# A change to a kernel

A Trainium2 kernel in raw Bass. Each change is traced through the code before it is run; then its result is given, and at the end why.

## The inputs

The reference program's inputs, by name, type and shape:

~~~text
L0_attn_x: float32 [2, 512, 512]
L0_attn_Wq: float32 [512, 512]
L0_attn_Wk: float32 [512, 128]
L0_attn_Wv: float32 [512, 128]
L0_attn_Wo: float32 [512, 512]
L0_ffn_w1q: float32 [1376, 128]
L0_ffn_a1: float32 [2, 512]
L0_ffn_b1: float32 [1376, 2]
L0_ffn_w3q: float32 [1376, 128]
L0_ffn_a3: float32 [2, 512]
L0_ffn_b3: float32 [1376, 2]
L0_ffn_w2q: float32 [512, 344]
L0_ffn_a2: float32 [2, 1376]
L0_ffn_b2: float32 [512, 2]
L1_attn_wq: float32 [512, 4096]
L1_attn_wk: float32 [512, 1024]
L1_attn_wv: float32 [512, 1024]
L1_attn_wo: float32 [4096, 512]
L1_ffn_w_gate_up: float32 [2752, 512]
L1_ffn_w_down: float32 [512, 1376]
~~~

## The kernel

This version passes the check below. Parts that the changes do not touch are left out, as marked.

~~~python
from contextlib import ExitStack
import concourse.bass as bass
from concourse import mybir
F32 = mybir.dt.float32
F32R = mybir.dt.float32r
BF16 = mybir.dt.bfloat16
ALU = mybir.AluOpType
ACT = mybir.ActivationFunctionType
AX_X = mybir.AxisListType.X
P = 128
B, T, D = 2, 512, 512
KT = D // P
NT = B * T // P
QT = T // P
# ... lines 15 to 28 left out
    def __init__(self, nc, m, ctx, name, banks, folded=False, fresh=False, stats=False, first=0, count=NT, ring=RING,
                 row=None, turns=None, wrap=NT, to=None, parted=None):
        sb = lambda n, shape: ctx.enter_context(nc.sbuf_tensor(f"{name}_{n}", shape, F32))
        sem = lambda n: m.once(nc.alloc_semaphore(f"{name}_{n}"))
        self.nc, self.m, self.folded, self.fresh = nc, m, folded, fresh
        self.first, self.count, self.ring, self.wrap = first, count, ring, wrap
        self.parted = parted or [range(first, first + count)]
        self.h_hi, self.h_lo = to or (m.h_hi, m.h_lo)
# ... lines 37 to 40 left out
        self.bank = turns or banks[0:ring]
# ... lines 42 to 46 left out
        self.stats, self.steps = stats or fresh, 0
        self.moments = 3 if self.stats else 2
        self.turned, self.hi_done, self.lo_done = sem("turned"), sem("hi_done"), sem("lo_done")
# ... lines 50 to 55 left out
        tiles = self.parted[part]
# ... lines 57 to 60 left out
    def variances(self, dve, part=0):
        nc, m = self.nc, self.m
        tiles = self.parted[part]
# ... lines 64 to 74 left out
    def inverses(self, dve, part=0):
        nc = self.nc
        ve, sd, y0, y1, y2, rstd = (self.mine(x, part) for x in (self.ve, self.sd, self.y0, self.y1, self.y2, self.rstd))
        dve.wait_ge(self.root, part + 1)
        self.link(dve, nc.vector.reciprocal(y0, sd))
        self.link(dve, nc.vector.tensor_tensor(y1, y0, y0, ALU.mult))
        self.link(dve, nc.vector.tensor_tensor(y2, y1, ve, ALU.mult))
        self.link(dve, nc.vector.tensor_scalar(y1, y2, -0.5, 1.5, ALU.mult, ALU.add))
        self.link(dve, nc.vector.tensor_tensor(rstd, y0, y1, ALU.mult))
# ... lines 84 to 86 left out
        at = (self.first + t) % self.wrap
        return slice(at * P, (at + 1) * P)
    def parts(self, dve):
        self.scales(dve)
        self.rows(dve, 0)
        self.rows(dve, 1)
        for t in range(self.count):
            if t + 2 < self.count:
                self.rows(dve, t + 2)
            self.low(dve, t)
# ... lines 97 to 110 left out
    def low(self, dve, t):
        nc, m = self.nc, self.m
        dve.wait_ge(self.hi_done, t + 1)
        nc.vector.tensor_tensor(self.h_lo[:, :, self.tokens(t)],
                                self.bank[t % len(self.bank)][:, :].rearrange("p (k n) -> p k n", k=KT),
                                self.h_hi[:, :, self.tokens(t)].bitcast(F32), ALU.subtract).then_inc(self.lo_done, 1)
        if self.folded:
            dve.wait_ge(self.f_hi_done, t + 1)
            nc.vector.tensor_tensor(m.f_lo[:, self.tokens(t)], self.fbank[t % self.ring][:, 0:P],
                                    m.f_hi[:, self.tokens(t)].bitcast(F32), ALU.subtract).then_inc(self.lo_done, 1)
    def roots(self, act, part=0):
        act.wait_ge(self.chain, self.moments + part * (self.moments + self.INVERSES))
        self.nc.scalar.activation(self.mine(self.sd, part), self.mine(self.ve, part), ACT.Sqrt).then_inc(self.root, 1)
    def high(self, act, t):
        nc, m = self.nc, self.m
        act.wait_ge(self.turned, t + 1)
        nc.scalar.activation(self.h_hi[:, :, self.tokens(t)],
                             self.bank[t % len(self.bank)][:, :].rearrange("p (k n) -> p k n", k=KT), ACT.Copy).then_inc(self.hi_done, 1)
        if self.folded:
            nc.scalar.activation(m.f_hi[:, self.tokens(t)], self.fbank[t % self.ring][:, 0:P],
                                 ACT.Copy).then_inc(self.f_hi_done, 1)
# ... lines 132 to 145 left out
    def wait(self, pe, tiles):
        pe.wait_ge(self.lo_done, self.per_tile * tiles)
NRAW = 6
# ... lines 149 to 166 left out
def load_feed_forward_piece(sp, m, inp, s, p):
    at, w = FF_TILES[s % len(FF_TILES)]
    if p == 2:
        src = inp["L1_down_t"][at:at + w, :]
    else:
        src = inp["L1_gate_up_t"].rearrange("(k p) n -> p k n", p=P)[:, :, FF * p + at:FF * p + at + w]
    sp.dma_start(feed_forward_piece(m.raw, s, p), src).then_inc(m.loaded[(3 * s + p) % NRAW], 16)
# ... lines 174 to 182 left out
    S_BANKS = [1, 2, 4, 4]
# ... lines 184 to 193 left out
        sb = lambda n, shape, dt=F32: ctx.enter_context(nc.sbuf_tensor(f"a1_{n}", shape, dt))
        ps = lambda n: ctx.enter_context(nc.psum_tensor(f"a1_{n}", [P, 512], F32))
        sem = lambda n: ctx.enter_context(nc.semaphore(f"a1_{n}"))
        next_w = [x.rearrange("p (r n) -> p r n", r=NRAW) for x in m.w_split]
        w_hi, w_lo = (x.rearrange("p (c k n) -> p c k n", c=NC, k=KT) for x in m.w_split)
# ... lines 199 to 206 left out
        nmax, rsum, rinv = sb("nmax", [P, 2, HPG]), sb("rsum", [P, 2, HPG]), sb("rinv", [P, 2, HPG])
        score = [ps(f"score{k}") for k in range(NS)]
        ring = [ps("ring0"), ps("ring1")]
        xo = [ps("xo0"), ps("xo1")]
        cbank = ps("cbank")
        done = 0 if fresh else QT
        ln = LayerNorm(nc, m, ctx, "n2", score, fresh=fresh, stats=True, first=done, count=NT - done, row=prob[1])
# ... lines 214 to 217 left out
        maxed, inverted, normed, ring_read, c_ready, rotated, v_ready, added = (
            sem(n) for n in ("maxed", "inverted", "normed", "ring_read", "c_ready", "rotated", "v_ready", "added"))
# ... lines 220 to 222 left out
        w_hi_done, w_ready = m.w1_hi_done, m.w1_ready
        split = 0 if fresh else AHEAD
        def products(u, c):
            if u == 0 and c % 3 == 2:
                return spare[:, 0:T], spare[:, T:2 * T]
            k = c % 3 if u == 0 else c % 2
            return rot_a[:, k, :], rot_b[:, k, :]
        def piece(g, k):
            return k % NRAW_A, m.loaded[k % NRAW_A], 16 * (10 // NRAW_A * g + k // NRAW_A + 1)
# ... lines 232 to 270 left out
            def three(out, l_hi, l_lo, r_hi, r_lo, start, stop):
                nc.tensor.matmul(out, l_hi, r_hi, start=start, stop=False)
                nc.tensor.matmul(out, l_hi, r_lo, start=False, stop=False)
                return nc.tensor.matmul(out, l_lo, r_hi, start=False, stop=stop)
# ... lines 275 to 469 left out
            def low(u, i, j):
                n = J_ALL * u + J_CUM[i] + j
                dve.wait_ge(pt_hi_done, n + 1)
                nc.vector.tensor_tensor(pt_lo[:, n % NPT, :], ring[n % 2][:, :],
                                        pt_hi[:, n % NPT, :].bitcast(F32), ALU.subtract).then_inc(ring_read, 1)
# ... lines 475 to 616 left out
            def high(u, i, j):
                n = J_ALL * u + J_CUM[i] + j
                act.wait_ge(turned, n + 1)
                if n >= NPT:
                    act.wait_ge(pt_used, n - NPT + 1)
                nc.scalar.activation(pt_hi[:, n % NPT, :], ring[n % 2][:, :], ACT.Copy).then_inc(pt_hi_done, 1)
# ... lines 623 to 639 left out
            def weights_high(g, c):
                slot, landed, count = piece(g, c)
                act.wait_ge(landed, count)
                if g >= 1:
                    act.wait_ge(x_made, NC * (2 * g - 1) + c + 1)
                nc.scalar.activation(w_hi[:, c, :, :], m.raw[:, slot, :].rearrange("p (k n) -> p k n", k=KT),
                                     ACT.Copy).then_inc(w_hi_done, 1)
# ... lines 647 to 770 left out
            def weights_low(g, c):
                pool.wait_ge(w_hi_done, NC * g + c + 1)
                nc.gpsimd.tensor_tensor(w_lo[:, c, :, :], m.raw[:, piece(g, c)[0], :].rearrange("p (k n) -> p k n", k=KT),
                                        w_hi[:, c, :, :].bitcast(F32), ALU.subtract).then_inc(w_ready, 1)
# ... lines 775 to 830 left out
    half, heads = HD0 // 2, row.shape[1] // HD0
# ... lines 832 to 842 left out
    at = NG * HPG * HD0
    return nc.gpsimd.tensor_tensor(m.k2[t][:, :, 2, :], rotated[:, at:at + NG * HD0].rearrange("p (g n) -> p g n", n=HD0),
                                   m.k2[t][:, :, 0, :].bitcast(F32), ALU.subtract)
def project0(nc, m, inp, fresh):
# ... lines 847 to 853 left out
    with ExitStack() as ctx:
        sb = lambda n, shape, dt=F32: ctx.enter_context(nc.sbuf_tensor(f"p0_{n}", shape, dt))
        ps = lambda n: ctx.enter_context(nc.psum_tensor(f"p0_{n}", [P, 512], F32))
        sem = lambda n: m.once(nc.alloc_semaphore(f"p0_{n}"))
# ... lines 858 to 860 left out
        w_hi, w_lo = sb("w_hi", [P, KT, W], F32R), sb("w_lo", [P, KT, W], F32R)
# ... lines 862 to 866 left out
        ln = LayerNorm(nc, m, ctx, "n0", [ps(f"turned{k}") for k in range(LayerNorm.RING)], fresh=fresh, wrap=H0_TILES, to=(m.h0_hi, m.h0_lo),
                       parted=PARTS, row=ln_rows.rearrange("p (r d) -> p r d", d=D))
        loaded, tables = [sem(f"loaded{k}") for k in range(KT)], sem("tables")
        w_hi_done, w_ready, v_read, v_ready, made, q_rotated, k_rotated, summed, hi_done, q_ready, k_ready = (sem(n) for n in (
            "w_hi_done", "w_ready", "v_read", "v_ready", "made", "q_rotated", "k_rotated", "summed", "hi_done", "q_ready", "k_ready"))
# ... lines 872 to 948 left out
            def high(t):
                r = rot_a[t % 2]
                act.wait_ge(summed, 2 * t + 1)
                nc.scalar.activation(m.q2[t][:, :, 0:4:2, :], twice(r[:, 0:QW]), ACT.Copy,
                                     scale=float(HD0) ** -0.5).then_inc(hi_done, 1)
                act.wait_ge(summed, 2 * t + 2)
                nc.scalar.activation(m.k2[t][:, :, 0:2, :], twice(r[:, QW:QW + KW]), ACT.Copy).then_inc(hi_done, 1)
            def weights_high(k):
                act.wait_ge(loaded[k], 16)
                nc.scalar.activation(w_hi[:, k, :], raw_w[k], ACT.Copy).then_inc(w_hi_done, 1)
# ... lines 959 to 987 left out
            def low(t):
                dve.wait_ge(hi_done, 2 * t + 1)
                query_low(nc, m, t, rot_a[t % 2]).then_inc(q_ready, 1)
# ... lines 991 to 1075 left out
def attend0(nc, m, inp):
    NU = B * NG // 2
    PAIRS = NG // 2
    X2 = 2
    S_BANKS = [1, 2, 4, 4]
    M_ALL = X2 * J_ALL
    NS = 3
    NE, NP, NQ = 3, 4, 2
    V1 = HD0 + 1
    VW = HD0 + V1
    QW, KW = NG * HPG * HD0, NG * HD0
# ... lines 1087 to 1092 left out
    done = m.hand_over()
    with ExitStack() as ctx:
        sb = lambda n, shape, dt=F32: ctx.enter_context(nc.sbuf_tensor(f"a0_{n}", shape, dt))
        ps = lambda n: ctx.enter_context(nc.psum_tensor(f"a0_{n}", [P, 512], F32))
        sem = lambda n: m.once(nc.alloc_semaphore(f"a0_{n}"))
        wo_hi, wo_lo = m.wo_hi, m.wo_lo
        k_rows = sb("k_rows", [P, 2, X2, T], F32R)
        q_rows, q_max = sb("q_rows", [P, HPG, P], F32R), sb("q_max", [P, NQ, HPG, P], F32R)
        nmax = sb("nmax", [P, 2, HPG, X2])
# ... lines 1102 to 1117 left out
        m.w_hi_done, m.w_ready = nc.alloc_semaphore("f0_w_hi_done"), nc.alloc_semaphore("f0_w_ready")
# ... lines 1119 to 1139 left out
        def _(pe):
            count = {"score": 0}
# ... lines 1142 to 1148 left out
            def claim_score():
                count["score"] += 1
                if count["score"] > NS:
                    pe.wait_ge(score_read, count["score"] - NS)
# ... lines 1153 to 1166 left out
            def turn_queries(u, i, again):
# ... lines 1168 to 1175 left out
                for r in range(HPG):
                    at = X2 * (HPG * p + r)
# ... lines 1178 to 1180 left out
            def scores(u, i, x, bank):
                if not live(u):
                    return
                per, n = HPG // S_BANKS[i], (i + 1) * P
# ... lines 1185 to 1191 left out
                        if u == 0:
                            pe.wait_ge(zeroed, 2)
                        if u == 1:
                            pe.wait_ge(zeroed, 5)
                scored_by[QT * u + i] = count["score"]
                if per == 1:
# ... lines 1198 to 1206 stand in the diff
            def turned_scores(u, i, x, j):
                if not live(u):
                    return
                mm = weight_at(u, i, x, j)
                if x == 0 and j == 0:
                    pe.wait_ge(qm_read, QT * u + i + 1)
# ... lines 1213 to 1215 left out
                last = nc.tensor.matmul(out, k_rows[:, u % 2, x, j * P:(j + 1) * P], q_max[:, (QT * u + i) % NQ, :, :],
# ... lines 1217 to 1221 left out
            def weigh(u, i, x, j):
                if not live(u):
                    return
                mm, first, last = weight_at(u, i, x, j), x == 0 and j == 0, x == 1 and j == i
# ... lines 1226 to 1243 left out
            def turn_tile(t):
                pe.wait_ge(head_ready, QT * (PAIRS * (t // QT + 1) - 1) + t % QT + 1)
                claim_qkbank(c_ready, t + 1)
                for k in range(KT):
                    heads = slice(k * P // HD0, (k + 1) * P // HD0)
# ... lines 1249 to 1270 left out
            for u in range(-1, NU + 1):
                first = 2 * (u - PAIRS - 1) if u in (PAIRS + 1, PAIRS + 2) else None
# ... lines 1273 to 1376 left out
        def _(dve):
            count = {"score": 0}
            def next_score():
                count["score"] += 1
                dve.wait_ge(scored, count["score"])
                return score[(count["score"] - 1) % NS]
            def maxima(u, i, x, bank):
                if not live(u):
                    return
                per, n = HPG // S_BANKS[i], (i + 1) * P
                if x == 0 and bank == 0 and QT * u + i >= 2:
                    dve.wait_ge(parted, 2 * (QT * u + i - 1))
                if per == 1:
                    if u == 0 and i == 2:
# ... lines 1391 to 1397 stand in the diff
                if not live(u):
                    return
                dve.wait_ge(keys_turned, u + 1)
                if u >= 2:
                    dve.wait_ge(t_scored, M_ALL * (u - 1))
                bank = qkbank if u else hbank
                nc.vector.tensor_copy(k_rows[0:64, u % 2, 0, :], bank[0:64, :]).then_inc(keys_read, 1)
                nc.vector.tensor_copy(k_rows[64:P, u % 2, 1, :], bank[64:P, :]).then_inc(keys_read, 1)
# ... lines 1406 to 1422 left out
            def take_heads(u, i):
                if not live(u):
                    return
                n, t, at = QT * u + i, (u // PAIRS) * QT + i, X2 * HPG * (u % PAIRS)
# ... lines 1427 to 1432 left out
                nc.vector.tensor_tensor(s, view[:, :, :, 0:HD0], s, ALU.add).then_inc(divided, 1)
# ... lines 1434 to 1436 left out
                to = head[:, t, at:at + X2 * HPG, :].rearrange("p (x h) n -> p h x n", x=X2)
                nc.vector.tensor_tensor(to, s, r.unsqueeze(3).to_broadcast([P, HPG, X2, HD0]), ALU.mult).then_inc(head_ready, 1)
            def low(t):
                dve.wait_ge(c_hi_done, t + 1)
                nc.vector.tensor_tensor(c_lo[:, t % 2, :, :], qkbank[:, :].rearrange("p (k n) -> p k n", k=KT),
                                        c_hi[:, t % 2, :, :].bitcast(F32), ALU.subtract).then_inc(c_ready, 1)
            def add_tile(t):
                nc.vector.tensor_tensor(m.x[:, t, :], next_score()[:, :], m.x[:, t, :], ALU.add).then_inc(score_read, 1)
                dve.wait_ge(score_read, count["score"])
                nc.vector.bn_stats(m.stats[:, t, :], m.x[:, t, :]).then_inc(stats_made, 1)
# ... lines 1447 to 1451 left out
            def low_row(t):
                dve.wait_ge(next_ln.hi_done, t + 1)
                tok = next_ln.tokens(t)
                nc.vector.tensor_tensor(m.h_lo[:, :, tok], next_score()[:, :].rearrange("p (k n) -> p k n", k=KT),
                                        m.h_hi[:, :, tok].bitcast(F32), ALU.subtract).then_inc(score_read, 1)
            def low_rank_low():
                dve.wait_ge(m.b_hi_done, 1)
                at = m.b_st[64:96, :]
# ... lines 1460 to 1464 left out
            for u in range(-1, NU + 1):
                first = 2 * (u - PAIRS - 1) if u in (PAIRS + 1, PAIRS + 2) else None
# ... lines 1467 to 1558 left out
            def high(u, i, x, j):
                if not live(u):
                    return
                mm = weight_at(u, i, x, j)
                act.wait_ge(exped, mm + 1)
                if mm >= NP:
                    act.wait_ge(weighed, mm - NP + 1)
                nc.scalar.activation(p_hi[:, mm % NP, :], prob[:, mm % NE, :], ACT.Copy).then_inc(p_hi_done, 1)
# ... lines 1567 to 1716 left out
def feed_forward0(nc, m, inp, ahead):
    NR = FQP // P
    GROUPS = 4
    LOW = slice(32, 64)
    tiles = [FQP * c + r * P for r in range(NR) for c in range(4)]
    NM = len(tiles)
    NPR, NPS = 3, 2
    PARTS, EARLY = 2 * NR, 2
    done = m.hand_over()
    with ExitStack() as ctx:
        sb = lambda n, shape, dt=F32: ctx.enter_context(nc.sbuf_tensor(f"f0_{n}", shape, dt))
        ps = lambda n: ctx.enter_context(nc.psum_tensor(f"f0_{n}", [P, 512], F32))
        sem = lambda n: m.once(nc.alloc_semaphore(f"f0_{n}"))
        w_hi, w_lo = m.w_both[:, 0, :, :], m.w_both[:, 1, :, :]
# ... lines 1731 to 1736 left out
        act_g, prod = sb("act_g", [P, 2, T]), sb("prod", [P, NPR, T])
        p_hi, p_lo = sb("p_hi", [P, NPS, T], F32R), sb("p_lo", [P, NPS, T], F32R)
        quarters = sb("quarters", [P, 2, T])
        z_hi, z_lo = sb("z_hi", [P, NR, T], F32R), sb("z_lo", [P, NR, T], F32R)
        out = [ps(f"out{k}") for k in range(QT)]
        gbank, ubank, tbank = [ps("gbank0"), ps("gbank1")], ps("ubank"), ps("tbank")
        ln = LayerNorm(nc, m, ctx, "n1", out, first=QT, count=QT, ring=2)
        next_ln = LayerNorm(nc, m, ctx, "n2a", [gbank[1]], count=QT, ring=1, row=ln.row)
        gate = lambda b, k: gbank[0 if b else k % 2]
# ... lines 1746 to 1753 left out
        t_made, t_hi_done, t_read, gated, upped, silued, prodded = (sem(n) for n in (
            "t_made", "t_hi_done", "t_read", "gated", "upped", "silued", "prodded"))
        p_hi_done, p_ready, summed, z_hi_done, z_ready, s_made, s_hi_done, s_read, downed, added, stats_made = (sem(n) for n in (
            "p_hi_done", "p_ready", "summed", "z_hi_done", "z_ready", "s_made", "s_hi_done", "s_read", "downed", "added",
            "stats_made"))
# ... lines 1759 to 1778 left out
            def weights_high(n):
                act.wait_ge(w_loaded[n], 16)
                nc.scalar.activation(gate_up_part(w_hi, n), gate_up_raw(m, n), ACT.Copy).then_inc(m.w_hi_done, 1)
# ... lines 1782 to 1851 left out
            def weights_low(n):
                pool.wait_ge(m.w_hi_done, n + 1)
                nc.gpsimd.tensor_tensor(gate_up_part(w_lo, n), gate_up_raw(m, n), gate_up_part(w_hi, n).bitcast(F32),
                                        ALU.subtract).then_inc(m.w_ready, 1)
# ... lines 1856 to 1918 left out
            def multiply(b, n):
                k = NM * b + n
                dve.wait_ge(silued, k + 1)
                dve.wait_ge(upped, k + 1)
                if k >= NPR:
                    j = k - NPR
                    dve.wait_ge(p_ready, j + 1)
                    dve.wait_ge(summed, 3 * (j // 4) + max(j % 4, 1))
                nc.vector.tensor_tensor(prod[:, k % NPR, :], act_g[:, k % 2, :], ubank[:, :], ALU.mult).then_inc(prodded, 1)
# ... lines 1928 to 1986 left out
        def _(pe):
            def three(to, l_hi, l_lo, r_hi, r_lo, start, stop):
                nc.tensor.matmul(to, l_hi, r_hi, start=start, stop=False)
                nc.tensor.matmul(to, l_hi, r_lo, start=False, stop=False)
                return nc.tensor.matmul(to, l_lo, r_hi, start=False, stop=stop)
# ... lines 1992 to 2007 left out
            def up_base(b, n, second):
                k, at = NM * b + n, tiles[n]
                bank = ubank if second else gate(b, k)
                tok, cols = slice(b * T, (b + 1) * T), slice(at, at + P)
# ... lines 2012 to 2020 left out
            def up_lora(b, n, second):
                k, at = NM * b + n, tiles[n]
# ... lines 2023 to 2028 left out
            def lora_down(k):
                n = k % NM
                piece = tiles[n] // P
# ... lines 2032 to 2047 left out
            def down(b, r):
# ... lines 2049 to 2051 left out
                for t in range(QT):
                    if b and r == 0:
                        pe.wait_ge(added, t + 1)
# ... lines 2055 to 2058 left out
                    tok = slice(t * P, (t + 1) * P)
# ... lines 2060 to 2070 left out
            for b in range(B):
                for n in range(NM):
# ... lines 2073 to 2091 left out
                    if b == 0 and n == QT + 1:
                        ln.wait(pe, QT)
                        down_rank(1)
                        make_fold(1)
                    if n % 4 == 3 and n >= 4:
                        down(b, n // 4 - 1)
                    if ahead and b and 0 <= n - FIRST < QT:
                        next_ln.turn(pe, n - FIRST)
            pe.wait_ge(prodded, NM * B)
            keep_busy(nc, m.ident_b, ubank, 5)
            lora_down(NM * B - 2)
# ... lines 2103 to 2112 stand in the diff
        sem = lambda n: ctx.enter_context(nc.semaphore(f"f1_{n}"))
        raw = m.raw
# ... lines 2115 to 2145 stand in the diff
            sp.wait_ge(m.stored, 16 * NT)
        @block.tensor
        def _(pe):
            def three(to, l_hi, l_lo, r_hi, r_lo, start, stop):
                nc.tensor.matmul(to, l_hi, r_hi, start=start, stop=False)
                nc.tensor.matmul(to, l_hi, r_lo, start=False, stop=False)
                return nc.tensor.matmul(to, l_lo, r_hi, start=False, stop=stop)
# ... lines 2153 to 2159 stand in the diff
                for k in range(KT):
                    tok = slice(b * T, (b + 1) * T)
# ... lines 2162 to 2232 stand in the diff
                for t in range(QT):
# ... lines 2234 to 2261 stand in the diff
        sem = lambda n: ctx.enter_context(nc.semaphore(n))
        m = Memory()
        m.x = sb("x", [P, NT, D])
        m.ident, m.mask_w = sb("ident", [P, P]), sb("mask_w", [P, T])
        m.mask = m.mask_w[:, T - P:T]
        m.ident_b, m.mask_b = (sb(n, [P, P], BF16) for n in ("ident_b", "mask_b"))
        m.stats = sb("stats", [P, NT, 6])
        pairs = [sem(f"x_loaded{k}") for k in range(NT // 2 + 1)]
        m.x_loaded = pairs[0:2] + [pairs[t // 2 + 1] for t in range(2, NT)]
        m.w1_hi_done, m.w1_ready = sem("w1_hi_done"), sem("w1_ready")
        m.f1_w_hi_done, m.f1_w_ready = sem("f1_w_hi_done"), sem("f1_w_ready")
        m.fetched, m.masks, m.stored = sem("fetched"), sem("masks"), sem("stored")
        m.fetched_all = 16
        m.x_in = x_in = inp["L0_attn_x"].rearrange("b (t p) d -> p (b t) d", p=P)
        x_out = out.rearrange("b (t p) d -> p (b t) d", p=P)
        m.h_hi, m.h_lo = sb("h_hi", [P, KT, NT * P], F32R), sb("h_lo", [P, KT, NT * P], F32R)
        m.raw = sb("raw", [P, NRAW, 512])
        m.loaded, m.loads_before = [sem(f"loaded{k}") for k in range(NRAW)], [0] * NRAW
# ... lines 2280 to 2287 left out
        def stage(name):
            scope = ExitStack()
            return scope, lambda n, shape, dt=F32: scope.enter_context(nc.sbuf_tensor(n, shape, dt)), name == phases[0]
        def pieces(x, width):
            return [x[:, at:at + width] for at in range(0, x.shape[1], width)]
        QW, KW = NG * HPG * 4 * HD0, NG * 4 * HD0
# ... lines 2294 to 2298 left out
        if "attn0" in phases:
            scope, ssb, fresh = stage("attn0")
            with scope:
# ... lines 2302 to 2306 left out
                rows = (NG * HPG + NG) * HD0
# ... lines 2308 to 2321 left out
        if "ffn0" in phases:
            scope, ssb, fresh = stage("ffn0")
            with scope:
                feed_forward0(nc, m, inp, "attn1" in phases)
        first_half.close()
        if "attn1" in phases:
            scope, ssb, fresh = stage("attn1")
            with scope:
                m.rope1 = ssb("rope1", [P, 4, T])
                m.rope1_in = inp["c_rope1"]
                attention1(nc, m, inp, fresh, "ffn1" in phases)
# ... lines 2333 to 2339 stand in the diff
            def _(sp):
                sp.dma_start(x_out, m.x[:, :, :]).then_inc(m.stored, 16)
                sp.wait_ge(m.stored, 16)
class Memory:
    def __init__(self):
        self.counted = []
# ... lines 2346 to 2348 left out
    def hand_over(self):
        done, self.counted = self.counted, []
# ... lines 2351 to 2422 left out
~~~

## The check

Each version is built for the chip and then run in the instruction-level simulator with its race detector on. The run must end, and the outputs must be finite and agree with the reference within bounds. A version can fail by a data race, a semaphore race, a deadlock, NaN or inf, wrong values, a read of memory that it has not written, or a refusal by the build. The simulator fills memory that was never written with NaN and refuses most reads of bytes that still belong to an earlier tile. The race detector takes semaphore waits and drains, with what follows from them, as order. Queue order serves between TensorE's matmuls and transposes, except in the row-tile case below; on another engine it does not order a compute instruction's write after an earlier compute instruction's read, whatever the distance. It also counts as data races, when nothing orders them, two engines on one PSUM bank and 32-partition quadrant, reads included; two matmuls from different row tiles of one tiling mode into one bank and quadrant; and two Pool instructions in which different Q7 cores both read or both write the same 16 partitions, the cores being counted from each operand's start partition. A wait on an engine's compute instruction covers its earlier compute instructions. Most reads of SBUF or PSUM bytes last written under another tensor's name are refused, padding included.

## Change 1, to the kernel above

~~~diff
--- before.py
+++ after.py
@@ -1198,9 +1198,11 @@
                     nc.tensor.matmul(out[:, 0:n], q_rows[:, bank, :], k_rows[:, u % 2, x, 0:n], start=True,
                                      stop=True).then_inc(scored, 1)
                     return
-                for h in range(per):
-                    nc.tensor.matmul(out[:, h * n:(h + 1) * n], q_rows[:, bank * per + h, :], k_rows[:, u % 2, x, 0:n],
-                                     start=(h == 0), stop=False)
+                heads = per // X2
+                first = (x * S_BANKS[i] + bank) * heads
+                for h in range(heads):
+                    to = out[:, X2 * h * n:X2 * (h + 1) * n].rearrange("p (x n) -> p x n", x=X2)
+                    nc.tensor.matmul(to, q_rows[:, first + h, :], k_rows[:, u % 2, 0:X2, 0:n], start=(h == 0), stop=False)
                 diagonal = out[:, 0:per * n].rearrange("p (h n) -> p h n", h=per)[:, :, i * P:n]
                 nc.tensor.matmul(diagonal, m.ident_b[:, :], m.mask_b[:, :].unsqueeze(1).to_broadcast([P, per, P]),
                                  start=False, stop=True).then_inc(scored, 1)
@@ -1391,7 +1393,8 @@
                         dve.wait_ge(zeroed, 3)
                     masked_maximum(nc, m, next_score(), n, nmax[:, i % 2, bank, x:x + 1]).then_inc(score_read, 1)
                     return
-                nc.vector.tensor_reduce(nmax[:, i % 2, bank * per:(bank + 1) * per, x],
+                at = (x * S_BANKS[i] + bank) * per
+                nc.vector.tensor_reduce(nmax[:, i % 2, :, :].rearrange("p h x -> p (h x)")[:, at:at + per],
                                         next_score()[:, 0:per * n].rearrange("p (h n) -> p h n", h=per),
                                         AX_X, ALU.max, negate=True).then_inc(score_read, 1)
             def read_keys(u):
@@ -2103,10 +2106,29 @@
             lora_down(NM * B - 1)
             down(B - 1, NR - 1)
             finish(B - 1)
-def feed_forward1(nc, m, inp, fresh, x_out):
+def feed_forward1(nc, m, inp, x_out):
     tiles = FF_TILES
     NM = len(tiles)
+    ALL = B * NM
+    PLAIN = 3
+    PRODUCTS, COMBINED, FOLDED = 7, 4, 7
+    M1, M2, M6, M7, M4, M5, M3 = range(1, PRODUCTS + 1)
+    GATE_LEFT, SHARED, UP_SHARED, UP_LEFT, GATE_SHARED, GATE_RIGHT, UP_RIGHT = range(1, FOLDED + 1)
+    S1, S2, S3, S4 = range(4)
+    N2 = T // 2
+    MIXED = 2 * KT
+    LAG = 2
     piece = feed_forward_piece
+    order = [(0, 0), (0, 1), (0, 2), (1, 0), (1, 1), (2, 0), (2, 1)]
+    order += [piece_of for s in range(PLAIN, ALL) for piece_of in ((s, 0), (s, 1), (s - 2, 2))]
+    order += [(ALL - 2, 2), (ALL - 1, 2)]
+    place = {piece_of: n + 1 for n, piece_of in enumerate(order)}
+    def fast(s):
+        return s >= PLAIN
+    def formed_at(s, product):
+        return PRODUCTS * (s - PLAIN) + product
+    def folded_at(s, step):
+        return FOLDED * (s - PLAIN) + step
     with ExitStack() as ctx:
         sb = lambda n, shape, dt=F32: ctx.enter_context(nc.sbuf_tensor(f"f1_{n}", shape, dt))
         ps = lambda n: ctx.enter_context(nc.psum_tensor(f"f1_{n}", [P, 512], F32))
@@ -2115,31 +2137,51 @@
         w_hi, w_lo = (x.rearrange("p (r n) -> p r n", r=NRAW) for x in m.w_split)
         act_g, prod = sb("act_g", [P, 2, T]), sb("prod", [P, 2, T])
         z_hi, z_lo = sb("z_hi", [P, 2, T], F32R), sb("z_lo", [P, 2, T], F32R)
+        mix = sb("mix", [P, KT, T])
+        t_hi, t_lo = sb("t_hi", [P, B, KT, T], F32R), sb("t_lo", [P, B, KT, T], F32R)
+        s_raw = sb("s_raw", [P, 2, COMBINED, 2 * P])
+        s_hi, s_lo = sb("s_hi", [P, 2, COMBINED, 2 * P], F32R), sb("s_lo", [P, 2, COMBINED, 2 * P], F32R)
+        gate_sum, up_sum = sb("gate_sum", [P, 2, T]), sb("up_sum", [P, 2, T])
+        kept, shared, up_shared, gate_shared = (sb(n, [P, 2, N2]) for n in ("kept", "shared", "up_shared", "gate_shared"))
         out = [ps(f"out{k}") for k in range(QT)]
         gbank, ubank = [ps("gbank0"), ps("gbank1")], [ps("ubank0"), ps("ubank1")]
-        done = 0 if fresh else QT
-        ln = LayerNorm(nc, m, ctx, "n3", out, fresh=fresh, stats=True, first=done, count=NT - done)
+        bank12, bank67, bank4, bank53 = gbank[1], ubank[1], gbank[0], ubank[0]
+        ln = LayerNorm(nc, m, ctx, "n3", out, stats=True, first=QT, count=NT - QT)
         gated, upped, silued, prodded, z_hi_done, z_ready, downed = (sem(n) for n in (
             "gated", "upped", "silued", "prodded", "z_hi_done", "z_ready", "downed"))
+        formed, kept_done, folded, combined, s_hi_done, s_ready = (sem(n) for n in (
+            "formed", "kept_done", "folded", "combined", "s_hi_done", "s_ready"))
+        mixed, t_hi_done, t_ready = (sem(n) for n in ("mixed", "t_hi_done", "t_ready"))
         w_hi_done, w_ready = m.f1_w_hi_done, m.f1_w_ready
         finished, added = sem("finished"), sem("added")
         block = ctx.enter_context(nc.Block())
-        ALL = B * NM
+        def halves(x, s):
+            return x[:, s % 2, :, 0:2 * tiles[s % NM][1]]
+        def combination(x, s, q):
+            return x[:, s % 2, q, 0:2 * tiles[s % NM][1]].rearrange("p (k n) -> p k n", k=2)
         def wait_down(engine, s):
             b, n = s // NM, s % NM
             if n == NM - 1:
                 engine.wait_ge(finished, QT * (b + 1))
             else:
                 engine.wait_ge(downed, (NM - 1) * b + n + 1)
+        def wait_loaded(engine, s, p):
+            n = 3 * s + p
+            engine.wait_ge(m.loaded[n % NRAW], 16 * (m.loads_before[n % NRAW] + n // NRAW + 1))
+        def wait_products(engine, s):
+            if fast(s):
+                engine.wait_ge(formed, formed_at(s, M3))
+            else:
+                engine.wait_ge(gated, s + 1)
+                engine.wait_ge(upped, s + 1)
         @block.sync
         def _(sp):
-            for s in range(ALL):
-                for p in range(3):
-                    n = 3 * s + p
-                    if n >= NRAW:
-                        sp.wait_ge(w_ready, n - NRAW + 1)
-                    if n >= NRAW or fresh:
-                        load_feed_forward_piece(sp, m, inp, s, p)
+            for s, p in order:
+                if s >= 2:
+                    sp.wait_ge(w_ready, place[s - 2, p])
+                    if p == 0 and fast(s - 2):
+                        sp.wait_ge(combined, COMBINED * (s - 2 - PLAIN + 1))
+                    load_feed_forward_piece(sp, m, inp, s, p)
             for t in range(NT):
                 sp.wait_ge(added, t + 1)
                 sp.dma_start(x_out[:, t, :], m.x[:, t, :]).then_inc(m.stored, 16)
@@ -2153,7 +2195,7 @@
             def up(s, p):
                 b, w = s // NM, tiles[s % NM][1]
                 bank = (gbank, ubank)[p][s % 2]
-                pe.wait_ge(w_ready, 3 * s + p + 1)
+                pe.wait_ge(w_ready, place[s, p])
                 if s >= 2:
                     pe.wait_ge((silued, prodded)[p], s - 1)
                 hi, lo = piece(w_hi, s, p), piece(w_lo, s, p)
@@ -2162,71 +2204,163 @@
                     last = three(bank[0:w, :], hi[:, k, :], lo[:, k, :], m.h_hi[:, k, tok], m.h_lo[:, k, tok],
                                  k == 0, k == KT - 1)
                 last.then_inc((gated, upped)[p], 1)
-            def down(s):
+            def product(to, l_hi, l_lo, r_hi, r_lo):
+                for k in range(2):
+                    last = three(to, l_hi[:, k, :], l_lo[:, k, :], r_hi[:, k, :], r_lo[:, k, :], k == 0, k == 1)
+                last.then_inc(formed, 1)
+            def products(s):
+                b, w, start = s // NM, tiles[s % NM][1], s == PLAIN
+                left, half = slice(0, N2), slice(N2, T)
+                first, second = slice(b * T, b * T + N2), slice(b * T + N2, (b + 1) * T)
+                g_hi, g_lo = piece(w_hi, s, 0), piece(w_lo, s, 0)
+                u_hi, u_lo = piece(w_hi, s, 1), piece(w_lo, s, 1)
+                top, low = slice(0, 2), slice(2, 4)
+                pe.wait_ge(w_ready, place[s, 0])
+                if start:
+                    pe.wait_ge(silued, s - 1)
+                else:
+                    pe.wait_ge(folded, folded_at(s - 1, GATE_LEFT))
+                product(bank12[0:w, left], g_hi[:, top, :], g_lo[:, top, :], m.h_hi[:, top, first], m.h_lo[:, top, first])
+                product(bank12[0:w, half], g_hi[:, low, :], g_lo[:, low, :], m.h_hi[:, low, first], m.h_lo[:, low, first])
+                down(s - LAG, 0)
+                pe.wait_ge(s_ready, s - PLAIN + 1)
+                if s in (PLAIN, NM):
+                    pe.wait_ge(t_ready, 2 + KT * b)
+                if start:
+                    pe.wait_ge(prodded, s - 1)
+                else:
+                    pe.wait_ge(folded, folded_at(s - 1, UP_SHARED))
+                product(bank67[0:w, left], combination(s_hi, s, S2), combination(s_lo, s, S2), t_hi[:, b, low, half],
+                        t_lo[:, b, low, half])
+                product(bank67[0:w, half], combination(s_hi, s, S3), combination(s_lo, s, S3), t_hi[:, b, top, half],
+                        t_lo[:, b, top, half])
+                pe.wait_ge(w_ready, place[s, 1])
+                if start:
+                    pe.wait_ge(silued, s)
+                else:
+                    pe.wait_ge(folded, folded_at(s - 1, UP_LEFT))
+                product(bank4[0:w, left], u_hi[:, low, :], u_lo[:, low, :], t_hi[:, b, low, left], t_lo[:, b, low, left])
+                down(s - LAG, 1)
+                if start:
+                    pe.wait_ge(prodded, s)
+                else:
+                    pe.wait_ge(folded, folded_at(s - 1, UP_RIGHT))
+                product(bank53[0:w, left], combination(s_hi, s, S1), combination(s_lo, s, S1), t_hi[:, b, top, left],
+                        t_lo[:, b, top, left])
+                product(bank53[0:w, half], combination(s_hi, s, S4), combination(s_lo, s, S4), m.h_hi[:, low, second],
+                        m.h_lo[:, low, second])
+                down(s - LAG, 2)
+                down(s - LAG, 3)
+            def down(s, t):
                 b, n, w = s // NM, s % NM, tiles[s % NM][1]
-                pe.wait_ge(z_ready, s + 1)
-                pe.wait_ge(w_ready, 3 * s + 3)
-                hi, lo = piece(w_hi, s, 2), piece(w_lo, s, 2)
-                for t in range(QT):
-                    if b and n == 0:
-                        pe.wait_ge(added, t + 1)
-                    tok = slice(t * P, (t + 1) * P)
-                    last = three(out[t][:, :], z_hi[0:w, s % 2, tok], z_lo[0:w, s % 2, tok], hi, lo, n == 0, n == NM - 1)
-                    if n == NM - 1:
-                        last.then_inc(finished, 1)
-                if n < NM - 1:
+                if t == 0:
+                    pe.wait_ge(z_ready, s + 1)
+                    pe.wait_ge(w_ready, place[s, 2])
+                if b and n == 0:
+                    pe.wait_ge(added, t + 1)
+                hi, lo, tok = piece(w_hi, s, 2), piece(w_lo, s, 2), slice(t * P, (t + 1) * P)
+                last = three(out[t][:, :], z_hi[0:w, s % 2, tok], z_lo[0:w, s % 2, tok], hi, lo, n == 0, n == NM - 1)
+                if n == NM - 1:
+                    last.then_inc(finished, 1)
+                elif t == QT - 1:
                     last.then_inc(downed, 1)
-            early = 0 if done else QT + 2
-            for t in range(early):
+            up(0, 0)
+            up(0, 1)
+            up(1, 0)
+            up(1, 1)
+            for t in range(ln.ring):
                 ln.turn(pe, t)
-            if not done:
-                ln.wait(pe, QT)
-            for s in range(ALL):
-                up(s, 0)
-                if s == 0:
-                    for t in range(early, ln.count):
-                        ln.turn(pe, t)
-                up(s, 1)
-                if s == 1:
-                    ln.wait(pe, ln.count)
-                if s >= 1:
-                    down(s - 1)
-            down(ALL - 1)
+            up(2, 0)
+            ln.turn(pe, ln.ring)
+            up(2, 1)
+            ln.wait(pe, QT)
+            for t in range(QT):
+                down(0, t)
+            for s in range(PLAIN, ALL):
+                products(s)
+            for s in range(ALL - LAG, ALL):
+                if s > PLAIN:
+                    for t in range(QT):
+                        down(s, t)
         @block.scalar
         def _(act):
             def weights_high(s, p):
-                n = 3 * s + p
-                act.wait_ge(m.loaded[n % NRAW], 16 * (m.loads_before[n % NRAW] + n // NRAW + 1))
+                wait_loaded(act, s, p)
                 if s >= 2:
-                    if p < 2:
-                        act.wait_ge((gated, upped)[p], s - 1)
+                    if p == 0 and not fast(s - 2):
+                        act.wait_ge(gated, s - 1)
+                    elif p < 2:
+                        wait_products(act, s - 2)
                     else:
                         wait_down(act, s - 2)
-                nc.scalar.activation(piece(w_hi, s, p), piece(raw, s, p), ACT.Copy).then_inc(w_hi_done, 1)
-            if not done:
-                ln.roots(act)
-            if done:
-                ln.roots(act)
-            if fresh:
-                for p in range(3):
-                    weights_high(0, p)
-            for t in range(ln.count):
-                ln.high(act, t)
-            for s in range(ALL):
+                k = slice(KT // 2, KT) if fast(s) and p == 1 else slice(0, KT)
+                hi, x = piece(w_hi, s, p), piece(raw, s, p)
+                if p < 2:
+                    hi, x = hi[:, k, :], x[:, k, :]
+                nc.scalar.activation(hi, x, ACT.Copy).then_inc(w_hi_done, 1)
+            def combinations_high(s):
+                act.wait_ge(combined, COMBINED * (s - PLAIN + 1))
+                if s >= 2:
+                    wait_products(act, s - 2)
+                nc.scalar.activation(halves(s_hi, s), halves(s_raw, s), ACT.Copy).then_inc(s_hi_done, 1)
+            def keep(s):
                 w = tiles[s % NM][1]
-                if s + 1 < ALL:
-                    weights_high(s + 1, 0)
-                    weights_high(s + 1, 1)
-                act.wait_ge(gated, s + 1)
+                act.wait_ge(formed, formed_at(s, M2))
+                if s >= PLAIN + 2:
+                    act.wait_ge(folded, folded_at(s - 2, SHARED))
+                nc.scalar.activation(kept[0:w, s % 2, :], bank12[0:w, 0:N2], ACT.Copy).then_inc(kept_done, 1)
+            def mix_high(b, part):
+                k = slice(2 * part, 2 * part + 2)
+                act.wait_ge(mixed, MIXED * b + KT + 2 * (part + 1))
+                nc.scalar.activation(t_hi[:, b, k, :], mix[:, k, :], ACT.Copy).then_inc(t_hi_done, 1)
+            def gate(s):
+                w = tiles[s % NM][1]
+                if fast(s):
+                    act.wait_ge(folded, folded_at(s, GATE_RIGHT))
+                else:
+                    act.wait_ge(gated, s + 1)
                 if s >= 2:
                     act.wait_ge(prodded, s - 1)
-                nc.scalar.activation(act_g[0:w, s % 2, :], gbank[s % 2][0:w, :], ACT.Silu).then_inc(silued, 1)
-                if s + 1 < ALL:
-                    weights_high(s + 1, 2)
+                x = gate_sum[0:w, s % 2, :] if fast(s) else gbank[s % 2][0:w, :]
+                nc.scalar.activation(act_g[0:w, s % 2, :], x, ACT.Silu).then_inc(silued, 1)
+            def hidden_high(s):
+                w = tiles[s % NM][1]
                 act.wait_ge(prodded, s + 1)
                 if s >= 2:
                     wait_down(act, s - 2)
                 nc.scalar.activation(z_hi[0:w, s % 2, :], prod[0:w, s % 2, :], ACT.Copy).then_inc(z_hi_done, 1)
+            weights_high(1, 0)
+            weights_high(1, 1)
+            weights_high(2, 0)
+            gate(0)
+            mix_high(0, 0)
+            mix_high(0, 1)
+            weights_high(2, 1)
+            ln.roots(act)
+            hidden_high(0)
+            gate(1)
+            weights_high(3, 0)
+            combinations_high(3)
+            for t in range(ln.ring):
+                ln.high(act, t)
+            weights_high(3, 1)
+            weights_high(1, 2)
+            hidden_high(1)
+            ln.high(act, ln.ring)
+            gate(2)
+            for s in range(PLAIN, ALL):
+                hidden_high(s - 1)
+                keep(s)
+                if s + 1 < ALL:
+                    weights_high(s + 1, 0)
+                    combinations_high(s + 1)
+                    weights_high(s + 1, 1)
+                weights_high(s - 1, 2)
+                if s in (PLAIN + 3, PLAIN + 4):
+                    mix_high(1, s - PLAIN - 3)
+                gate(s)
+            hidden_high(ALL - 1)
+            weights_high(ALL - 1, 2)
         @block.vector
         def _(dve):
             def add_out(b):
@@ -2234,28 +2368,154 @@
                     dve.wait_ge(finished, QT * b + t + 1)
                     xt = m.x[:, QT * b + t, :]
                     nc.vector.tensor_tensor(xt, out[t][:, :], xt, ALU.add).then_inc(added, 1)
-            ln.parts(dve)
-            for s in range(ALL):
+            def combine(s):
+                wait_loaded(dve, s, 0)
+                wait_loaded(dve, s, 1)
+                if s >= PLAIN + 2:
+                    dve.wait_ge(s_ready, s - 2 - PLAIN + 1)
+                g, u, n = piece(raw, s, 0), piece(raw, s, 1), COMBINED * (s - PLAIN)
+                c = [combination(s_raw, s, q) for q in range(COMBINED)]
+                nc.vector.tensor_tensor(c[S1], u[:, 0:2, :], u[:, 2:4, :], ALU.add).then_inc(combined, 1)
+                nc.vector.tensor_tensor(c[S3], g[:, 0:2, :], u[:, 0:2, :], ALU.subtract).then_inc(combined, 1)
+                dve.wait_ge(combined, n + 1)
+                nc.vector.tensor_tensor(c[S2], c[S1], g[:, 0:2, :], ALU.subtract).then_inc(combined, 1)
+                dve.wait_ge(combined, n + 3)
+                nc.vector.tensor_tensor(c[S4], g[:, 2:4, :], c[S2], ALU.subtract).then_inc(combined, 1)
+            def whole(b, k):
+                if b:
+                    dve.wait_ge(ln.lo_done, QT)
+                    dve.wait_ge(t_ready, 2)
+                tok = slice(b * T, (b + 1) * T)
+                nc.vector.tensor_tensor(mix[:, k, :], m.h_hi[:, k, tok].bitcast(F32), m.h_lo[:, k, tok].bitcast(F32),
+                                        ALU.add).then_inc(mixed, 1)
+            def difference(b, n):
+                top, low, left, half = slice(0, 2), slice(2, 4), slice(0, N2), slice(N2, T)
+                to, x, y = [((top, left), (top, half), (top, left)), ((top, half), (low, half), (top, half)),
+                            ((low, half), (low, half), (top, left)), ((low, left), (low, half), (low, left))][n]
+                dve.wait_ge(mixed, MIXED * b + KT + n)
+                nc.vector.tensor_tensor(mix[:, to[0], to[1]], mix[:, x[0], x[1]], mix[:, y[0], y[1]],
+                                        ALU.subtract).then_inc(mixed, 1)
+            def mix_low(k):
+                dve.wait_ge(t_hi_done, 2 + k // 2 + 1)
+                nc.vector.tensor_tensor(t_lo[:, 1, k, :], mix[:, k, :], t_hi[:, 1, k, :].bitcast(F32),
+                                        ALU.subtract).then_inc(t_ready, 1)
+            def mix_second(n):
+                if n < KT:
+                    whole(1, n)
+                elif n < MIXED:
+                    difference(1, n - KT)
+                elif MIXED + 2 <= n < MIXED + 2 + KT:
+                    mix_low(n - MIXED - 2)
+            left, half = slice(0, N2), slice(N2, T)
+            def fold_early(s):
                 w = tiles[s % NM][1]
+                common, up_common = shared[0:w, s % 2, :], up_shared[0:w, s % 2, :]
+                dve.wait_ge(kept_done, s - PLAIN + 1)
+                if s >= PLAIN + 2:
+                    dve.wait_ge(silued, s - 1)
+                nc.vector.tensor_tensor(gate_sum[0:w, s % 2, left], kept[0:w, s % 2, :], bank12[0:w, half],
+                                        ALU.add).then_inc(folded, 1)
+                dve.wait_ge(formed, formed_at(s, M7))
+                nc.vector.tensor_tensor(common, kept[0:w, s % 2, :], bank67[0:w, left], ALU.add).then_inc(folded, 1)
+                dve.wait_ge(folded, folded_at(s, SHARED))
+                nc.vector.tensor_tensor(up_common, common, bank67[0:w, half], ALU.add).then_inc(folded, 1)
+                dve.wait_ge(formed, formed_at(s, M4))
+                dve.wait_ge(folded, folded_at(s, UP_SHARED))
+                nc.vector.tensor_tensor(up_sum[0:w, s % 2, left], up_common, bank4[0:w, left],
+                                        ALU.subtract).then_inc(folded, 1)
+            def fold_late(s):
+                w = tiles[s % NM][1]
+                dve.wait_ge(formed, formed_at(s, M3))
+                nc.vector.tensor_tensor(gate_shared[0:w, s % 2, :], shared[0:w, s % 2, :], bank53[0:w, left],
+                                        ALU.add).then_inc(folded, 1)
+                dve.wait_ge(folded, folded_at(s, GATE_SHARED))
+                nc.vector.tensor_tensor(gate_sum[0:w, s % 2, half], gate_shared[0:w, s % 2, :], bank53[0:w, half],
+                                        ALU.add).then_inc(folded, 1)
+                nc.vector.tensor_tensor(up_sum[0:w, s % 2, half], up_shared[0:w, s % 2, :], bank53[0:w, left],
+                                        ALU.add).then_inc(folded, 1)
+            def multiply(s):
+                w = tiles[s % NM][1]
+                if fast(s):
+                    dve.wait_ge(folded, folded_at(s, UP_RIGHT))
+                else:
+                    dve.wait_ge(upped, s + 1)
                 dve.wait_ge(silued, s + 1)
-                dve.wait_ge(upped, s + 1)
                 if s >= 2:
                     dve.wait_ge(z_ready, s - 1)
-                nc.vector.tensor_tensor(prod[0:w, s % 2, :], act_g[0:w, s % 2, :], ubank[s % 2][0:w, :],
+                up = up_sum[0:w, s % 2, :] if fast(s) else ubank[s % 2][0:w, :]
+                nc.vector.tensor_tensor(prod[0:w, s % 2, :], act_g[0:w, s % 2, :], up,
                                         ALU.mult).then_inc(prodded, 1)
+            def hidden_low(s):
+                w = tiles[s % NM][1]
                 dve.wait_ge(z_hi_done, s + 1)
                 nc.vector.tensor_tensor(z_lo[0:w, s % 2, :], prod[0:w, s % 2, :], z_hi[0:w, s % 2, :].bitcast(F32),
                                         ALU.subtract).then_inc(z_ready, 1)
-                if s == NM:
+            for k in range(KT):
+                whole(0, k)
+            for n in range(KT):
+                difference(0, n)
+            ln.variances(dve)
+            multiply(0)
+            ln.inverses(dve)
+            for t in range(ln.ring):
+                ln.rows(dve, t)
+            hidden_low(0)
+            combine(3)
+            multiply(1)
+            ln.low(dve, 0)
+            ln.rows(dve, ln.ring)
+            ln.low(dve, 1)
+            ln.low(dve, 2)
+            hidden_low(1)
+            ln.low(dve, ln.ring)
+            combine(4)
+            multiply(2)
+            for s in range(PLAIN, ALL):
+                hidden_low(s - 1)
+                if s < NM:
+                    mix_second(2 * (s - PLAIN))
+                fold_early(s)
+                if s + 2 < ALL:
+                    combine(s + 2)
+                fold_late(s)
+                multiply(s)
+                if s < NM:
+                    mix_second(2 * (s - PLAIN) + 1)
+                if s == NM + 1:
                     add_out(0)
+            hidden_low(ALL - 1)
             add_out(1)
         @block.gpsimd
         def _(pool):
-            for s in range(ALL):
-                for p in range(3 if s == 0 and not fresh else 0, 3):
-                    pool.wait_ge(w_hi_done, 3 * s + p + 1)
-                    nc.gpsimd.tensor_tensor(piece(w_lo, s, p), piece(raw, s, p), piece(w_hi, s, p).bitcast(F32),
-                                            ALU.subtract).then_inc(w_ready, 1)
+            def weights_low(s, p):
+                pool.wait_ge(w_hi_done, place[s, p])
+                k = slice(KT // 2, KT) if fast(s) and p == 1 else slice(0, KT)
+                lo, x, hi = piece(w_lo, s, p), piece(raw, s, p), piece(w_hi, s, p).bitcast(F32)
+                if p < 2:
+                    lo, x, hi = lo[:, k, :], x[:, k, :], hi[:, k, :]
+                nc.gpsimd.tensor_tensor(lo, x, hi, ALU.subtract).then_inc(w_ready, 1)
+            def combinations_low(s):
+                pool.wait_ge(s_hi_done, s - PLAIN + 1)
+                nc.gpsimd.tensor_tensor(halves(s_lo, s), halves(s_raw, s), halves(s_hi, s).bitcast(F32),
+                                        ALU.subtract).then_inc(s_ready, 1)
+            def mix_low(part):
+                k = slice(2 * part, 2 * part + 2)
+                pool.wait_ge(t_hi_done, part + 1)
+                nc.gpsimd.tensor_tensor(t_lo[:, 0, k, :], mix[:, k, :], t_hi[:, 0, k, :].bitcast(F32),
+                                        ALU.subtract).then_inc(t_ready, 1)
+            weights_low(1, 0)
+            weights_low(1, 1)
+            weights_low(2, 0)
+            weights_low(2, 1)
+            mix_low(0)
+            mix_low(1)
+            for s in range(PLAIN - 1, ALL):
+                if s + 1 < ALL:
+                    weights_low(s + 1, 0)
+                    combinations_low(s + 1)
+                    weights_low(s + 1, 1)
+                weights_low(s - 1, 2)
+            weights_low(ALL - 1, 2)
 def program(nc, inp, out, phases=("attn0", "ffn0", "attn1", "ffn1")):
     with ExitStack() as ctx:
         sb = lambda n, shape, dt=F32: ctx.enter_context(nc.sbuf_tensor(n, shape, dt))
@@ -2333,7 +2593,7 @@
         if "ffn1" in phases:
             scope, ssb, fresh = stage("ffn1")
             with scope:
-                feed_forward1(nc, m, inp, fresh, x_out)
+                feed_forward1(nc, m, inp, x_out)
             return
         with nc.Block() as block:
             @block.sync
~~~

### Trace

1. Hunks in order.
 - `scores`: for per > 1, one matmul now covers both x of a head, into `out[:, X2*h*n:...]`, with moving operand `k_rows[:, u%2, 0:X2, 0:n]`.
 - `maxima`: writes a flat slice of `nmax` starting at `at`.
 - `feed_forward1` head: `order`, `place`, index helpers; `fresh` is gone.
 - Allocation: `mix`, `t_hi/lo`, `s_raw/hi/lo`, sums, `kept` and others; the same eight PSUM banks, four of them also named `bank12`, `bank67`, `bank4`, `bank53`; semaphores `formed`, `kept_done`, `folded`, `combined`, `s_hi_done`, `s_ready`, `mixed`, `t_hi_done`, `t_ready`.
 - SP loads follow `order`; PE gets `products` and a split `down`; Act, DVE and Pool are reordered.
 - The call in `program` drops `fresh`.

2. `scores` by numbers, with four heads (`S_BANKS` 4 gives per 1). At i=0, per=4, heads=2, n=128: x=0 takes heads 0,1 and x=1 takes 2,3; each matmul is 256 columns. At i=1, per=2, heads=1, n=256: 512 columns, one bank, with `first` running 0,1,2,3. Column block X2*h+x holds (head first+h, x). The reduce starts at `(x*S+bank)*per` = X2*first, and flat "(h x)" gives the same pair. The values agree. `start=(h == 0)` clears the bank once, and later blocks are disjoint columns that overwrite.

3. Does the x=0 call now read `k_rows[..., 1, :]` too early? `read_keys` writes x=0 then x=1, each incrementing `keys_read`, and the `zeroed` waits are 2 and 5. The condition around the PE waits is left out, as is the reader of `nmax`. The printed WAR wait, `x == 0 and bank == 0` on `parted`, still precedes the first write. This stays open, with no visible fault.

4. Order tables. `place`: (0,0..2)=1..3, (1,0)=4, (1,1)=5, (2,0)=6, (2,1)=7, (3,0)=8, (3,1)=9, (1,2)=10, (4,0)=11, (4,1)=12, (2,2)=13. Act emits (1,0),(1,1),(2,0),(2,1),(3,0),(3,1),(1,2), then (s+1,0),(s+1,1),(s-1,2); Pool emits the same. The last are (ALL-2,2) and (ALL-1,2). Counts match, as the old Pool loop skipped s=0 when not fresh, so 3 were already counted.

5. Loads. The old code loaded n < 6 only when fresh, so s=0,1 are there already. Load (5,0) waits `w_ready` 8 and `combined` 4. Load (5,1) follows on the same SP queue, so the combine wait covers its raw slot also. Each slot has its own semaphore.

6. Algebra. `difference` makes top-left B12-B11=T1, top-half B22-B12=T3, low-half B22-T1=T2, low-left T2-B21=T4. `combine` makes S1=A21+A22, S3=A11-A21, S2=S1-A11, S4=A12-S2. Products are A11B11, A12B21, S2T2, S3T3, A22T4, S1T1, S4B22. Folds give M1+M2, M1+M6+M7-M4, M1+M6+M5+M3, M1+M6+M7+M5. These are the four right blocks. For a fast s only the low half of the up weights is split, and only `u_hi[:, low, :]` is read.

7. PSUM. M2's start flag clears the bits of M1's bank, but M1 is complete and its data stays, as the Trainium skill says of `first_mm`. `keep` waits M2, and DVE waits `kept_done` before touching bank12. DVE reads bank67 after M7, bank4 after M4, bank53 after M3. Rewrites wait GATE_LEFT, UP_SHARED, UP_LEFT, UP_RIGHT of s-1, each the last reader. At s=3: gbank[1] waits silued 2, ubank[1] prodded 2, gbank[0] silued 3, ubank[0] prodded 3. Each fold has one PSUM input.

8. DVE write after read, which queue order does not serve. `shared`, `up_shared` and `gate_shared` of s-2 were read by folds before `dve.wait_ge(folded, folded_at(s, UP_RIGHT))` in `multiply(s-2)`. `up_sum` was read by `multiply(s-2)`; `hidden_low(s-2)` waits z_hi_done, whose Act waited prodded. `s_raw` waits `s_ready` of s-2. `mix` differences each wait the previous count; `whole(1,k)` waits t_ready 2. `prod` waits z_ready s-1. All covered.

9. Other reuse. `s_hi` waits M3 of s-2; `s_lo` follows through s_hi_done. `kept` waits SHARED of s-2. `gate_sum` waits silued s-1. `z_hi`/`z_lo` follow `wait_down(s-2)`.

10. Start-up deadlock? DVE makes mixed 8 first, then variances; Act's gate(0) needs gated 1 and mix_high needs 6 and 8. `combinations_high(3)` needs `combine(3)`, behind hidden_low(0); hidden_high(0) is earlier on Act. ln.high(3) needs turn(3), which follows up(2,0) and rows(3); rows(3) follows multiply(1) and low(0), both fed by earlier Act work. Is the LayerNorm order altered? rows 0,1,2, low 0, rows 3, low 1,2,3 equals that of `parts` with a ring of 3, which the literal indices need; `RING` is left out.

11. Middle trip s=4. PE's down(2,0) needs z_ready 3 and w_ready 13; Act and Pool reach (2,2) at s=3 after down(0). DVE `combine(6)` needs loads after w_ready 11 and 12 and combined 8, all from earlier trips. No circle.

12. Second batch. mix_second n=0..7 runs at s=3..6, mix_low n=10..13 at s=8,9. Act's mix_high at s=6 and 7 needs mixed 14 and 16, reached at the ends of trips 5 and 6. PE at s=NM waits t_ready 6, so NM must be at least 10; `FF_TILES` is left out.

13. Turnover and end. `add_out(0)` at s=NM+1 follows down(NM-1) in that trip; PE's down(NM,t) in trip NM+2 waits added t+1. The final two downs have z_ready ALL from `hidden_low(ALL-1)` and the last two weight pieces. `finished` serves n=NM-1 and `downed` the others.

14. Space. Additions are 8+32+8+16+8+8 = 80 KiB per partition. Visible others: x 16, h 32, raw 12, w_split about 24, act/prod/z 16, near 3 for masks: about 183 KiB against about 208 KiB usable. LayerNorm's rows are unseen but small. PSUM stays at eight banks.

15. Weighing. No visible line fails. The riskiest new access is the DVE rewrite of `shared` slots, closed by the UP_RIGHT wait in `multiply(s-2)`. What remains is the hidden key waits and `nmax` readers, and the length of `FF_TILES`. A pass is expected.

Verdict before the run: it passes the check (chance of passing: 77 in 100).

### Result

The version passed the check.

## Why change 1 passed

A near version was refused by the build:

~~~text
AssertionError: tensor_tensor: in0 and in1 cannot both be in PSUM; an instruction reads at most one non-scalar input from PSUM (copy one to SBUF first)
  line 2589, in program: feed_forward1(nc, m, inp, x_out)
  line 2357, in feed_forward1: @block.vector
  line 2470, in _: fold_early(s)
  line 2409, in fold_early: nc.vector.tensor_tensor(gate_sum[0:w, s % 2, left], bank12[0:w, left], bank12[0:w, half],
~~~

From that version to this one:

~~~diff
--- before.py
+++ after.py
@@ -2143,5 +2143,5 @@
         s_hi, s_lo = sb("s_hi", [P, 2, COMBINED, 2 * P], F32R), sb("s_lo", [P, 2, COMBINED, 2 * P], F32R)
         gate_sum, up_sum = sb("gate_sum", [P, 2, T]), sb("up_sum", [P, 2, T])
-        shared, up_shared, gate_shared = (sb(n, [P, 2, N2]) for n in ("shared", "up_shared", "gate_shared"))
+        kept, shared, up_shared, gate_shared = (sb(n, [P, 2, N2]) for n in ("kept", "shared", "up_shared", "gate_shared"))
         out = [ps(f"out{k}") for k in range(QT)]
         gbank, ubank = [ps("gbank0"), ps("gbank1")], [ps("ubank0"), ps("ubank1")]
@@ -2150,6 +2150,6 @@
         gated, upped, silued, prodded, z_hi_done, z_ready, downed = (sem(n) for n in (
             "gated", "upped", "silued", "prodded", "z_hi_done", "z_ready", "downed"))
-        formed, folded, combined, s_hi_done, s_ready = (sem(n) for n in (
-            "formed", "folded", "combined", "s_hi_done", "s_ready"))
+        formed, kept_done, folded, combined, s_hi_done, s_ready = (sem(n) for n in (
+            "formed", "kept_done", "folded", "combined", "s_hi_done", "s_ready"))
         mixed, t_hi_done, t_ready = (sem(n) for n in ("mixed", "t_hi_done", "t_ready"))
         w_hi_done, w_ready = m.f1_w_hi_done, m.f1_w_ready
@@ -2220,5 +2220,5 @@
                     pe.wait_ge(silued, s - 1)
                 else:
-                    pe.wait_ge(folded, folded_at(s - 1, SHARED))
+                    pe.wait_ge(folded, folded_at(s - 1, GATE_LEFT))
                 product(bank12[0:w, left], g_hi[:, top, :], g_lo[:, top, :], m.h_hi[:, top, first], m.h_lo[:, top, first])
                 product(bank12[0:w, half], g_hi[:, low, :], g_lo[:, low, :], m.h_hi[:, low, first], m.h_lo[:, low, first])
@@ -2304,4 +2304,10 @@
                     wait_products(act, s - 2)
                 nc.scalar.activation(halves(s_hi, s), halves(s_raw, s), ACT.Copy).then_inc(s_hi_done, 1)
+            def keep(s):
+                w = tiles[s % NM][1]
+                act.wait_ge(formed, formed_at(s, M2))
+                if s >= PLAIN + 2:
+                    act.wait_ge(folded, folded_at(s - 2, SHARED))
+                nc.scalar.activation(kept[0:w, s % 2, :], bank12[0:w, 0:N2], ACT.Copy).then_inc(kept_done, 1)
             def mix_high(b, part):
                 k = slice(2 * part, 2 * part + 2)
@@ -2345,4 +2351,5 @@
             for s in range(PLAIN, ALL):
                 hidden_high(s - 1)
+                keep(s)
                 if s + 1 < ALL:
                     weights_high(s + 1, 0)
@@ -2404,11 +2411,11 @@
                 w = tiles[s % NM][1]
                 common, up_common = shared[0:w, s % 2, :], up_shared[0:w, s % 2, :]
-                dve.wait_ge(formed, formed_at(s, M2))
+                dve.wait_ge(kept_done, s - PLAIN + 1)
                 if s >= PLAIN + 2:
                     dve.wait_ge(silued, s - 1)
-                nc.vector.tensor_tensor(gate_sum[0:w, s % 2, left], bank12[0:w, left], bank12[0:w, half],
+                nc.vector.tensor_tensor(gate_sum[0:w, s % 2, left], kept[0:w, s % 2, :], bank12[0:w, half],
                                         ALU.add).then_inc(folded, 1)
                 dve.wait_ge(formed, formed_at(s, M7))
-                nc.vector.tensor_tensor(common, bank12[0:w, left], bank67[0:w, left], ALU.add).then_inc(folded, 1)
+                nc.vector.tensor_tensor(common, kept[0:w, s % 2, :], bank67[0:w, left], ALU.add).then_inc(folded, 1)
                 dve.wait_ge(folded, folded_at(s, SHARED))
                 nc.vector.tensor_tensor(up_common, common, bank67[0:w, half], ALU.add).then_inc(folded, 1)
~~~

The fold of M1 and M2 is where the near version broke, because both products lie in `bank12`. The near version fed `bank12[0:w, left]` and `bank12[0:w, half]` to one `tensor_tensor`, and the build refused it: "in0 and in1 cannot both be in PSUM". Its next fold paired `bank12` with `bank67`, the same fault, but the message names only the first.

The rule comes from the message. The Trainium skill's PSUM page gives the chip's side: at most one tensor input from PSUM, since a second is read as zeros with no error. The near version on a chip is not run.

Here `keep` copies M1 to SBUF on ScalarE after `act.wait_ge(formed, formed_at(s, M2))`, so both products are complete. VectorE waits `kept_done` before its own read of `bank12`, which also keeps the two engines off that bank at once. `kept[0:w, s % 2, :]` then replaces the PSUM operand in both folds, leaving one PSUM input each.

GATE_LEFT is thereby the last reader of `bank12`, and its increment follows `kept_done`, so the TensorE wait on `folded_at(s - 1, GATE_LEFT)` covers both readers. A `kept` slot is rewritten only after SHARED of s - 2, its last reader. The pass settles nothing about the chip.

The trace in hindsight. The forecast was right. Step 7 decided it: "Each fold has one PSUM input", with `keep` and the GATE_LEFT wait on the rewrite; step 9 closed the reuse of `kept`. Step 15 named the `shared` slots as riskiest instead; that access is sound, but the near version broke at the operands of step 7. Recounted and agreeing: `place` 8 to 13, `mixed` 14 and 16, 80 KiB added and about 183 KiB visible. Steps 3, 10, 12 and 14 rested partly on left-out lines: the key waits and `nmax` readers, `RING`, `FF_TILES`, the LayerNorm buffers. The pass shows that none of these made this run fail; it does not show their values.

To carry over. When products that share PSUM are combined on VectorE, count the PSUM tensor inputs of each instruction; where one is first copied to SBUF, check the wait before the copy, the wait before the other engine reads that bank, and that the bank's rewrite waits for both readers.
